# A change to a kernel

A Trainium2 kernel in raw Bass. Each change is traced through the code before it is run; then its result is given, and at the end why.

## The inputs

From the reference program:

~~~python
kernel_name = 'mk_flamingo_gated_d2_seqx_r8_3d5a85'
~~~

The reference program's inputs, by name, type and shape:

~~~text
x: float32 [4, 512, 128]
ctx_1024: float32 [4, 77, 128]
g_xattn: float32 [2]
g_ffn: float32 [2]
L0_xattn_ln_l_w: float32 [128]
L0_xattn_ln_l_b: float32 [128]
L0_xattn_ln_c_w: float32 [128]
L0_xattn_ln_c_b: float32 [128]
L0_xattn_Wq: float32 [128, 1024]
L0_xattn_Wkv: float32 [128, 2048]
L0_xattn_Wo: float32 [1024, 128]
L0_xattn_bo: float32 [128]
L0_ffn_gate_w: float32 [16, 128]
L0_ffn_gate_b: float32 [16]
L0_ffn_We1: float32 [16, 128, 64]
L0_ffn_be1: float32 [16, 64]
L0_ffn_We2: float32 [16, 64, 128]
L0_ffn_be2: float32 [16, 128]
L0_ffn_We3: float32 [16, 128, 64]
L0_ffn_be3: float32 [16, 64]
L0_ffn_ws1: float32 [128, 128]
L0_ffn_bs1: float32 [128]
L0_ffn_ws2: float32 [128, 128]
L0_ffn_bs2: float32 [128]
L0_ffn_ws3: float32 [128, 128]
L0_ffn_bs3: float32 [128]
L1_ffn_Wg: float32 [128, 8]
L1_ffn_alpha: float32 [8]
L1_ffn_ln_w: float32 [8, 128]
L1_ffn_ln_b: float32 [8, 128]
L1_ffn_fc1_w: float32 [8, 128, 512]
L1_ffn_fc1_b: float32 [8, 512]
L1_ffn_fc2_w: float32 [8, 512, 128]
L1_ffn_fc2_b: float32 [8, 128]
~~~

## The kernel

This version passes the check below. Parts that the changes do not touch are left out, as marked.

~~~python
from contextlib import ExitStack
import concourse.bass as bass
from concourse import mybir
ALU = mybir.AluOpType
ACT = mybir.ActivationFunctionType
AX = mybir.AxisListType
F32 = mybir.dt.float32
U32 = mybir.dt.uint32
F32R = mybir.dt.float32r
P = 128
B, N, D = 4, 512, 128
S = 77
# ... lines 13 to 17 left out
E1, F1 = 8, 512
# ... lines 19 to 43 left out
def build(nc, a, out, stage=9):
    ctx = ExitStack()
    with ctx:
# ... lines 47 to 50 left out
        def part(name, region, words, shape):
            return nc.alloc_sbuf_tensor_at(name, shape, F32R, offset=at[region] + 4 * words)
        def sem(name):
            return ctx.enter_context(nc.semaphore(name))
# ... lines 55 to 58 left out
        T2 = sb("T2", [P, W, P])
# ... lines 60 to 63 left out
        ident = sb("ident", [P, P])
# ... lines 65 to 88 left out
        fc1 = R2[:, 0:E1 * F1].rearrange("p (e f) -> p e f", e=E1)
        fc2 = R1[:, 0:4096].rearrange("p (e f d) -> p e f d", e=E1, f=4)
# ... lines 91 to 109 left out
        def r4(shape_free, dt=F32, parts=P):
# ... lines 111 to 119 left out
            if len(shape_free) > 1:
                v = v.rearrange(f"p ({names}) -> p {names}", **{f"a{k}": q for k, q in enumerate(shape_free)})
            return v
        pr = r4([W, E0])
        scr = r4([W, E0])
        t4 = r4([9, W * 4])
        beat = r4([W, 4, 4])
        beat2 = r4([W, 4, 4])
        top = r4([W, 8])
        topi = r4([W, 8], U32)
        topf = r4([W, 8])
        oh1 = r4([W, E0])
        oh2 = r4([W, E0])
        comb = r4([W, E0])
        small = r4([6, W])
        low = sb("low", [P, 4, 4])
        iota_e = sb("iota_e", [P, E0])
        from_last = sb("from_last", [P, E1])
        def rounded(name, shape):
            return sb(name + "_words", shape), part(name, name + "_words", 0, shape)
        combT_words, combT = rounded("combT", [P, N * B])
        sel0_words, sel0 = rounded("sel0", [P, E0 // 2, P])
        sel1_words, sel1 = rounded("sel1", [P, E1, P])
        be2_hi_words, be2_hi = rounded("be2_hi", [P, D])
        be2_lo_words, be2_lo = rounded("be2_lo", [P, D])
        Av = A[:, :, :].rearrange("p b n -> p (b n)")
        def slots(region, lo, n):
            return region[:, lo:lo + n * N].rearrange("p (s n) -> p s n", s=n)
        silu = slots(Av, 0, 3)
        glu = slots(Av, 3 * N, 3)
        A_hi = part("A_hi", "R1", 0, [P, B, HS])
        A_lo = part("A_lo", "A", 0, [P, B, HS])
        latb_lo = part("latb_lo", "Y", 0, [P, B, P])
        latb = Y[:, B:2 * B, :]
        glu_hi = part("glu_hi", "A", 6 * N, [P, 3, N])
        glu_lo = part("glu_lo", "R4", 0, [P, 3, N])
        we1_hi = part("we1_hi", "R3", 0, [P, E0, F0])
        we3_hi = part("we3_hi", "R3", E0 * F0, [P, E0, F0])
        we2_hi = part("we2_hi", "R3", 2 * E0 * F0, [P, E0 // 2, D])
        ws1_hi, ws2_hi, ws3_hi = (part(f"ws{k + 1}_hi", "R3", 3 * E0 * F0 + k * D, [P, D]) for k in range(3))
        we1_lo, we3_lo = (part(f"{k}_lo", k, 0, [P, E0, F0]) for k in ("we1", "we3"))
        we2_lo = part("we2_lo", "we2", 0, [P, E0 // 2, D])
# ... lines 162 to 167 stand in the diff
        fc2_lo = part("fc2_lo", "R1", 0, [P, E1, 4, D])
        x1_hi = part("x1_hi", "Y", 0, [P, W, P])
        x1_lo = part("x1_lo", "Y2", 0, [P, W, P])
        gelu = slots(R3, 0, 4)
        yt = slots(R3, 4 * N, 2)
        cbs = slots(R3, 6 * N, 2)
        gelu_hi = part("gelu_hi", "R4", 0, [P, 4, N])
        gelu_lo = part("gelu_lo", "R4", 4 * N, [P, 4, N])
        b1c = sb("b1c", [P, E1 * 4])
        R3o = [0]
        def r3(*shape_free, parts=P):
            n = 1
            for q in shape_free:
                n *= q
            v = R3[0:parts, R3o[0]:R3o[0] + n]
            R3o[0] += n
            if len(shape_free) > 1:
                names = " ".join(f"a{k}" for k in range(len(shape_free)))
                v = v.rearrange(f"p ({names}) -> p {names}", **{f"a{k}": q for k, q in enumerate(shape_free)})
            return v
        Dt = r3(NR, ROWW)
        mh = r3(NR, ROWW)
        du = r3(NR, CW)
        codes = r3(64)
        rows_up = r3(S + 1)
        rows_down = r3(S + 1)
        picked = r3(2, ROWW)
        found = r3(64)
        bb2 = r3(2 * W)
        R4o[0] = 0
        Rh = r4([NR + 1, ROWW + 1])
        Dsk = r4([NR, ROWW])
        V = r4([NR, ROWW])
        cand = r4([2 * CW + 2])
        won = r4([2 * CW + 2])
        mirror = r4([ROWW])
        cross = r4([12, 1])
        bbS = r4([B, 2, 2, G16])
        R4o[0] = 8 * N
        same, pick1, pick2, rest, comb1 = (r4([W, E1]) for _ in range(5))
        best1, best2, first1, first2, gap, half_tanh, share1, share2, ratio = (r4([W]) for _ in range(9))
# ... lines 209 to 212 left out
        unskew = du.rearrange("p t w -> p (t w)")[:, 0:(NR + 1) * G16].rearrange("p (i c) -> p i c", c=G16)
        def strided(ap, off, *dims):
            return bass.AP(ap.tensor, ap.offset + off, [list(ap.ap[0])] + [list(d) for d in dims])
        jj1 = sb("jj1", [P, CW])
        jj2 = sb("jj2", [P, ROWW])
        keys = sb("keys", [P, 2 * CW + 2])
        own_chunk = sb("own_chunk", [P, G16])
        one_row = sb("one_row", [P, W])
        steps_w = sb("steps_w", [P, ROWW])
        pc = sb("pc", [P, 24])
        (pl, is_down, is_up, m16, kc, m15, sgn, cc, c64a, c64b, sgn2, k64, gbase, ubase, first, block_last, off, hB, last_col,
         q0, q1, c64e) = (pc[:, n:n + 1] for n in range(22))
        jrow = sb("jrow", [S, N])
        vcol = sb("vcol", [S, 2, B])
        Mb = R3[0:S, 0:4 * N].rearrange("p (b n) -> p b n", b=B)
        away = R4[0:S, 0:4 * N].rearrange("p (b n) -> p b n", b=B)
        span = sb("span", [S, 2, B])
        aligned = T1[:, :, :].rearrange("p w n -> p (w n)")
        vq = sb("vq", [S, 4, B])
        vd = sb("vd", [S, 2, B])
        PS = ctx.enter_context(nc.psum_tensor("PS", [P, 8, 512], F32))
        def bank(k, n=512, parts=P, lo=0):
            return PS[0:parts, k, lo:lo + n]
        in_x, in_ctx, in_rows, in_wkv, in_wq, in_wo, in_small, in_e0, in_fc1, in_fc2 = map(sem, [
            "in_x", "in_ctx", "in_rows", "in_wkv", "in_wq", "in_wo", "in_small", "in_e0", "in_fc1", "in_fc2"])
        const0, consts, sel_ready, dve_consts = map(sem, ["const0", "consts", "sel_ready", "dve_consts"])
        ln_math, ln_var, ln_sqrt, ln_shift, ln_dve, ln_act = map(sem, [
            "ln_math", "ln_var", "ln_sqrt", "ln_shift", "ln_dve", "ln_act"])
        t_done, t_evac = map(sem, ["t_done", "t_evac"])
        blocks_done, blocks_act, blocks_dve = map(sem, ["blocks_done", "blocks_act", "blocks_dve"])
        prep_done, prep_act, prep_dve, misc_act, misc_dve = map(sem, [
            "prep_done", "prep_act", "prep_dve", "misc_act", "misc_dve"])
        lat_slot, b_slot, score_done, exp_done, softmax_step, pt_done, pt_free, pv_done, pv_free = map(sem, [
            "lat_slot", "b_slot", "score_done", "exp_done", "softmax_step", "pt_done", "pt_free", "pv_done", "pv_free"])
        logits_done, route, route_exp, combT_done, comb_hi, comb_lo = map(sem, [
            "logits_done", "route", "route_exp", "combT_done", "comb_hi", "comb_lo"])
        in_ln_c, ln_c_done, ln_c_out = map(sem, ["in_ln_c", "ln_c_done", "ln_c_out"])
        be2_split = sem("be2_split")
        b1_done, b1_out, fc1_scaled = map(sem, ["b1_done", "b1_out", "fc1_scaled"])
        up0, silu0, glu0, cb0, scaled0, glu_hi_done, glu_lo_done, down0, acc0 = map(sem, [
# ... lines 253 to 259 stand in the diff
        dtw_init, row_done, pre_done = map(sem, ["dtw_init", "row_done", "pre_done"])
        bb_step, bb_done, bbT_done, bbT_out, dtw_consts = map(sem, [
            "bb_step", "bb_done", "bbT_done", "bbT_out", "dtw_consts"])
        cross_step, choice_step, marked, passed, unskewed = map(sem, [
            "cross_step", "choice_step", "marked", "passed", "unskewed"])
        back, vcol_done, mask_done, al_done = map(sem, ["back", "vcol_done", "mask_done", "al_done"])
        up1, gelu1, cb1, cbs1, gelu_hi_done, gelu_lo_done, down1, y1_used, acc1 = map(sem, [
            "up1", "gelu1", "cb1", "cbs1", "gelu_hi_done", "gelu_lo_done", "down1", "y1_used", "acc1"])
        al_out, al_turned = map(sem, ["al_out", "al_turned"])
        t_hi = sem("t_hi")
        stored = sem("stored")
        T_LAT, T_X1, T_E0, T_X2, T_E1, T_OUT = range(6)
        block = ctx.enter_context(nc.Block())
        xv = a["x"].rearrange("b (c w) d -> (b c) w d", w=W)
        ov = out.rearrange("b (c w) d -> (b c) w d", w=W)
        N_ROWS_DMA = len(COL) + 1
# ... lines 276 to 282 stand in the diff
            lo, hi = COST_BANKS[k]
            return bank(2 + k, (hi - lo) * S).rearrange("p (w i) -> p w i", i=S)
        def cost_rows_down(k):
            lo, hi = COST_BANKS[k]
            return strided(bank(2 + k), S - 1, [S, hi - lo], [-1, NR])
        def cost_out(k):
            lo, hi = COST_BANKS[k]
            return Dt[:, :, lo:hi].rearrange("p i w -> p w i")
        def token_blocks(eng_copy, g):
            src = bank(g % 2).rearrange("p (w b k h) -> p w b k h", w=4, b=B, h=2)
            ins = None
            for h in range(2):
                eng_copy(strided(Av, (16 * h + 4 * g) * P, [P, 4], [C, B], [1, G16]), src[:, :, :, :, h])
                ins = eng_copy(strided(Av, (31 - 16 * h - 4 * g) * P + G16, [-P, 4], [C, B], [1, G16]),
                               src[:, :, :, :, h])
            return ins
        def skewed(c, up):
            p0 = c if up else 2 * G16 - 1 - c
            n = (NR - c) * ROWW
            dst, src = (q.rearrange("p t w -> p (t w)") for q in (Dsk, Dt))
            def part_of(ap, word):
                row = list(ap.ap[0])[0]
                return bass.AP(ap.tensor, ap.offset + p0 * row + word, [[2 * G16 * row, B], [1, n]])
            return part_of(dst, c * ROWW), part_of(src, 0)
        B_GROUPS = [range(0, 4), range(4, 8), range(8, 10)]
        PT_BANKS = [0, 1, 7]
        COMB_BANKS = [2, 5, 6, 7]
        LN_CTX, LN_LAT, LN_E0, LN_DTW, LN_G1 = range(5)
        LN_BY_ACT = [w for w in range(W) if w % 3 == 1]
        LN_BY_DVE = [w for w in range(W) if w % 3 != 1]
        def ln_wait(eng, k, w=W - 1):
            if k == LN_LAT:
                eng.wait_ge(ln_dve, B + w + 1)
                return
            eng.wait_ge(ln_dve, B + W + len(LN_BY_DVE) * (k - LN_E0) + sum(q <= w for q in LN_BY_DVE))
            if w > 0:
                eng.wait_ge(ln_act, len(LN_BY_ACT) * (k - LN_E0) + sum(q <= w for q in LN_BY_ACT))
        SPLIT0 = [(w[:, :], w_hi[:, :], w_lo[:, :])
                  for w, w_hi, w_lo in ((ws1, ws1_hi, ws1_lo), (ws3, ws3_hi, ws3_lo), (ws2, ws2_hi, ws2_lo))]
        SPLIT0 += [(w[:, :, :], w_hi[:, :, :], w_lo[:, :, :])
                   for w, w_hi, w_lo in ((we1, we1_hi, we1_lo), (we3, we3_hi, we3_lo), (we2, we2_hi, we2_lo))]
# ... lines 324 to 344 left out
        def _(sp):
            sp.dma_start(cn[:, :, :], a["ctx_1024"].rearrange("b s d -> s b d")).then_inc(in_ctx, 16)
            for k, name in enumerate(("L0_xattn_ln_c_w", "L0_xattn_ln_c_b")):
# ... lines 348 to 377 left out
            sp.dma_start(fc1, a["L1_ffn_fc1_w"].rearrange("e d f -> d e f")).then_inc(in_fc1, 16)
            sp.dma_start(fc2, a["L1_ffn_fc2_w"].rearrange("e (f i) d -> i e f d", i=P)).then_inc(in_fc2, 16)
# ... lines 380 to 388 left out
        def _(g):
            g.memset(ident[:, :], 0.0).then_inc(const0, 1)
# ... lines 391 to 393 left out
            g.affine_select(out=ident[:, :], in_=ident[:, :], compare_op=ALU.not_equal, fill=1.0, base=0,
# ... lines 395 to 420 left out
            def lat_copy(n, b, j):
# ... lines 422 to 425 left out
                g.tensor_tensor(latb_lo[:, j, :], latb[:, j, :], latb_hi[:, j, :].bitcast(F32), ALU.subtract
# ... lines 427 to 430 left out
            def A_low(b):
                g.wait_ge(A_hi_done, b + 1)
                g.tensor_tensor(A_lo[:, b, :], A[:, b, :], A_hi[:, b, :].bitcast(F32), ALU.subtract).then_inc(A_lo_done, 1)
# ... lines 434 to 458 left out
            for n, (w, w_hi, w_lo) in enumerate(SPLIT0):
                g.wait_ge(w0_hi, n + 1)
                g.tensor_tensor(w_lo, w, w_hi.bitcast(F32), ALU.subtract).then_inc(w0_lo, 1)
            for k in range(4):
# ... lines 463 to 465 left out
                g.tensor_tensor(x0_lo[:, r, :], T1[:, r, :], x0_hi[:, r, :].bitcast(F32), ALU.subtract).then_inc(x0_lo_done, 1)
            g.wait_ge(be2_split, 2)
            g.wait_ge(sel_ready, 9)
            g.tensor_tensor(be2_lo[0:E0, :], be2[0:E0, :], be2_hi[0:E0, :].bitcast(F32), ALU.subtract).then_inc(be2_split, 1)
# ... lines 470 to 494 left out
            made(g.tensor_scalar(sgn2, is_down, -4.0, 2.0, ALU.mult, ALU.add))
            made(g.tensor_scalar(off, is_down, 2.0 * N + 2.0, 0.0, ALU.mult, ALU.add))
            all_made()
            made(g.tensor_tensor(kc, pl, m16, ALU.add))
            made(g.tensor_scalar(hB, is_up, 4096.0, 0.0, ALU.mult, ALU.add))
            made(g.tensor_scalar(q0, is_up, 0.25, 0.0, ALU.mult, ALU.add))
            made(g.tensor_scalar(q1, is_down, 0.25, 0.0, ALU.mult, ALU.add))
            all_made()
            made(g.tensor_tensor(cc, kc, sgn, ALU.mult))
            made(g.tensor_scalar(k64, kc, 64.0, 0.5, ALU.mult, ALU.add))
            all_made()
            made(g.tensor_tensor(cc, cc, m15, ALU.add))
            made(g.tensor_scalar(gbase, is_down, 64.0, k64, ALU.mult, ALU.add))
            made(g.tensor_scalar(ubase, is_down, 62.0, k64, ALU.mult, ALU.add))
            all_made()
            made(g.tensor_scalar(c64b, cc, 64.0, 2.0, ALU.mult, ALU.add))
            made(g.tensor_scalar(c64a, cc, 64.0, 1.0, ALU.mult, ALU.add))
            made(g.tensor_scalar(c64e, cc, 64.0, 64.0, ALU.mult, ALU.add))
            made(g.tensor_scalar(first, cc, 0.0, BIG, ALU.is_gt, ALU.mult))
            made(g.tensor_scalar(block_last, cc, G16 - 1.0, BIG, ALU.is_equal, ALU.mult))
            made(g.tensor_scalar(keys[:, 2 * CW + 1:2 * CW + 2], gbase, 1.0, 0.0, ALU.mult, ALU.add))
            made(g.tensor_scalar(gbase, gbase, 1.0, 0.5, ALU.mult, ALU.add))
            made(g.tensor_scalar(ubase, ubase, 1.0, 1.5, ALU.mult, ALU.add))
            all_made()
            made(g.tensor_scalar(jj2[:, 0:CW], steps_w[:, 0:CW], 2.0, c64b, ALU.mult, ALU.add))
            made(g.tensor_scalar(jj1[:, :], steps_w[:, 0:CW], 2.0, c64a, ALU.mult, ALU.add))
            made(g.tensor_scalar(jj2[:, CW:ROWW], block_last, 1.0, -1.0, ALU.mult, ALU.add))
            made(g.tensor_scalar(keys[:, 0:ROWW], steps_w[:, :], sgn2, gbase, ALU.mult, ALU.add))
            made(g.tensor_scalar(keys[:, ROWW:2 * CW + 1], steps_w[:, 0:CW], sgn2, ubase, ALU.mult, ALU.add))
            made(g.tensor_scalar(own_chunk[:, :], steps_w[:, 0:G16], cc, 1.0, ALU.is_equal, ALU.mult))
            made(g.tensor_scalar(one_row[:, :], steps_w[:, 0:W], kc, 1.0, ALU.is_equal, ALU.mult))
            all_made()
            made(g.tensor_tensor(keys[:, CW:ROWW], keys[:, CW:ROWW], q0, ALU.add))
            made(g.tensor_tensor(keys[:, 0:1], keys[:, 0:1], q1, ALU.add))
            assert dc[0] == N_DTW_CONSTS, dc[0]
            g.wait_ge(ln_dve, B + W + len(LN_BY_DVE) * (LN_DTW - LN_E0) + 1)
            var, rstd = lnw[:, 5, :], lnw[:, 10, :]
            g.tensor_tensor(bb2[:, 0:W], var, rstd, ALU.mult).then_inc(bb_step, 1)
            g.wait_ge(bb_step, 1)
            g.tensor_tensor(bb2[:, 0:W], bb2[:, 0:W], rstd, ALU.mult).then_inc(bb_step, 1)
            g.wait_ge(bb_step, 2)
# ... lines 536 to 558 stand in the diff
            v.sem_inc(glu0, 3)
            v.sem_inc(gelu_lo_done, 4)
            v.sem_inc(y1_used, 2)
            def col(name, k=0):
                return cols[:, COL[name] + k:COL[name] + k + 1]
            m = [0]
            def ln_step(ins):
                ins.then_inc(ln_math, 1)
                m[0] += 1
            def ln_so_far():
                v.wait_ge(ln_math, m[0])
            def ln_statistics(k, src, n, ready, forms, parts=P):
                for w in range(n):
                    ready(w)
                    ins = v.bn_stats(stats[0:parts, w, :], src[:, w, :])
                ln_step(ins)
                ln_so_far()
                q = lnw[0:parts, :, 0:n]
                st = stats[0:parts, 0:n, :]
                v.tensor_tensor(q[:, 1, :], st[:, :, 1], st[:, :, 4], ALU.subtract)
                v.tensor_tensor(q[:, 0, :], st[:, :, 1], st[:, :, 4], ALU.add)
                ln_step(v.tensor_tensor(q[:, 2, :], st[:, :, 2], st[:, :, 5], ALU.add))
                ln_so_far()
                ln_step(v.scalar_tensor_tensor(out=q[:, 4, :], in0=q[:, 1, :], scalar=0.25, in1=q[:, 1, :],
                                               op0=ALU.mult, op1=ALU.mult))
                v.tensor_scalar(q[:, 3, :], q[:, 0, :], 0.5, None, ALU.mult)
                ln_so_far()
                ln_step(v.scalar_tensor_tensor(out=q[:, 5, :], in0=q[:, 2, :], scalar=1.0 / D, in1=q[:, 4, :],
                                               op0=ALU.mult, op1=ALU.add))
                ln_so_far()
                f = len(forms)
                for i, (scale, shift) in enumerate(forms):
                    ins = v.tensor_scalar(q[:, 6 + i, :], q[:, 5, :], scale, shift, ALU.mult, ALU.add)
                ins.then_inc(ln_var, 1)
                var, root, rstd = q[:, 6:6 + f, :], q[:, 8:8 + f, :], q[:, 10:10 + f, :]
                v.wait_ge(ln_sqrt, k + 1)
                ln_step(v.reciprocal(rstd, root))
                ln_so_far()
                ln_step(v.scalar_tensor_tensor(out=root, in0=rstd, scalar=-0.5, in1=var, op0=ALU.mult, op1=ALU.mult))
                ln_so_far()
# ... lines 599 to 602 left out
            def ln_apply(src, dst, ws, i=0, parts=P):
# ... lines 604 to 606 left out
                for w in ws:
                    v.tensor_scalar(dst[:, w, :], src[:, w, :], lnw[0:parts, 3, w:w + 1],
                                    lnw[0:parts, 10 + i, w:w + 1], ALU.subtract, ALU.mult).then_inc(ln_dve, 1)
            ONE_NORM = [(1.0, EPS)]
            TWO_NORMS = [(1.0 + EPS, EPS * EPS)]
            def add_back(k, groups=range(4)):
                for g in groups:
                    v.wait_ge(t_done, 4 * k + g + 1)
# ... lines 615 to 623 left out
            for g in range(4):
                v.wait_ge(t_done, 4 * T_LAT + g + 1)
# ... lines 626 to 645 left out
            def attention(b, last):
# ... lines 647 to 652 left out
                v.tensor_scalar(T2[:, :, bass.ds(b * C, C)], bank(6).rearrange("p (w c) -> p w c", w=W),
# ... lines 654 to 689 left out
            def comb_low_group(order, g, k, n):
                v.wait_ge(comb_hi, order + 1)
                r = slice(N * g, N * g + N)
                v.tensor_tensor(combT[LO:LO + n, r], bank(k, parts=n), combT[0:n, r].bitcast(F32), ALU.subtract
                                ).then_inc(comb_lo, 1)
            def comb_low(layer, n):
                for g, k in enumerate(COMB_BANKS):
# ... lines 697 to 705 left out
            did(v.tensor_tensor(scr, lg, per_token(small[:, 0, :], E0), ALU.subtract))
# ... lines 707 to 757 left out
            def block0(b, last):
                for u in range(9):
# ... lines 760 to 766 left out
                    v.tensor_tensor(glu_lo[:, u % 3, :], glu[:, u % 3, :], glu_hi[:, u % 3, :].bitcast(F32),
                                    ALU.subtract).then_inc(glu_lo_done, 1)
# ... lines 769 to 773 left out
            def last_block_added(w):
                if w == 0:
                    add_back(T_X2, range(3))
                if w == 12:
                    add_back(T_X2, [3])
                v.wait_ge(t_evac, 4 * T_X2 + w // 4 + 1)
# ... lines 780 to 831 left out
            def rises(n):
                lo, hi = CHOICE[n]
                v.tensor_tensor(rise[:, lo:hi, 0:CW], V[:, lo:hi, 1:ROWW], V[:, lo:hi, 0:CW], ALU.subtract
# ... lines 835 to 912 left out
            for n, t in enumerate(range(NR - 1, -1, -1)):
# ... lines 914 to 939 left out
            v.tensor_tensor(vd[:, :, :], vd[:, :, :], down, ALU.subtract).then_inc(vcol_out, 1)
# ... lines 941 to 943 left out
            v.scalar_tensor_tensor(out=span[:, 0, :], in0=vcol[:, 0, :], scalar=-1.0, in1=vcol[:, 1, :],
                                   op0=ALU.mult, op1=ALU.subtract).then_inc(vcol_out, 1)
            v.tensor_tensor(span[:, 1, :], vcol[:, 1, :], vcol[:, 0, :], ALU.subtract).then_inc(vcol_out, 1)
            v.wait_ge(vcol_out, 6)
            for b in range(B):
                v.wait_ge(away_done, b + 1)
                v.tensor_scalar(Mb[:, b, :], away[:, b, :], span[:, 1, b:b + 1], None, ALU.is_le).then_inc(mask_done, 1)
# ... lines 951 to 960 left out
            high_halves(T_E1, T2, x1_hi)
            def gelu_low(b, u):
                n = 32 * b + u
                v.wait_ge(gelu_hi_done, n + 1)
                v.tensor_tensor(gelu_lo[:, u % 4, :], gelu[:, u % 4, :], gelu_hi[:, u % 4, :].bitcast(F32),
                                ALU.subtract).then_inc(gelu_lo_done, 1)
# ... lines 967 to 1000 left out
            did(v.tensor_tensor(gap, best1, best2, ALU.subtract))
# ... lines 1002 to 1055 left out
            def block_out(g):
                v.wait_ge(t_done, 4 * T_OUT + g + 1)
# ... lines 1058 to 1067 left out
        def _(s):
# ... lines 1069 to 1093 left out
            s.activation(ln_c[:, :], bank(6, 2), ACT.Copy).then_inc(ln_c_out, 1)
            for n in range(N_PREP):
                if BY_ACT[n]:
                    s.wait_ge(prep_done, n + 1)
                    if n == I_CT:
                        s.activation(cT[:, :, :], bank(2 + n % 4, B * S).rearrange("p (b s) -> p b s", b=B), ACT.Copy,
# ... lines 1100 to 1104 left out
                    else:
                        prep_out(n, lambda o, i: s.activation(o, i, ACT.Copy)).then_inc(prep_act, 1)
# ... lines 1107 to 1109 left out
                if n >= I_BT and n < I_B and (n - I_BT) % 3 == 2 and b < B:
# ... lines 1111 to 1113 left out
                    s.activation(A_hi[:, b, :], A[:, b, :], ACT.Copy).then_inc(A_hi_done, 1)
# ... lines 1115 to 1120 left out
            def exps(n, jj):
                s.wait_ge(pt_done, 3 * n + 3)
                h0 = 0
                for k, nh in enumerate(SCORE_HEADS):
# ... lines 1125 to 1128 left out
            def weights_out(n, b, j):
                for g in range(3):
# ... lines 1131 to 1135 left out
                    if g < 2:
                        s.activation(PT[:, k0:k0 + 4, P * j:P * j + P], src, ACT.Copy).then_inc(pt_free, 1)
                    else:
                        s.activation(PT[:, 8, P * j:P * j + P], src[:, 0, :], ACT.Copy)
                        s.activation(PT[0:KC[9], 9, P * j:P * j + P], src[0:KC[9], 1, :], ACT.Copy).then_inc(pt_free, 1)
# ... lines 1141 to 1150 left out
            def t_copy(k, dst):
                for g in range(4):
                    s.wait_ge(t_done, 4 * k + g + 1)
                    s.activation(dst[:, 4 * g:4 * g + 4, :], bank(g % 2).rearrange("p (w n) -> p w n", w=4),
                                 ACT.Copy).then_inc(t_evac, 1)
            s.wait_ge(in_e0, 16 * 8)
            for w, w_hi, _ in SPLIT0:
                s.activation(w_hi, w, ACT.Copy).then_inc(w0_hi, 1)
            s.wait_ge(sel_ready, 9)
            for k in (0, LO):
                s.activation(be2_hi[k:k + E0, :], be2[k:k + E0, :], ACT.Copy).then_inc(be2_split, 1)
# ... lines 1162 to 1164 left out
            def comb_high_group(order, g, k, n):
                s.wait_ge(combT_done, order + 1)
                s.activation(combT[0:n, N * g:N * g + N], bank(k, parts=n), ACT.Copy).then_inc(comb_hi, 1)
            def comb_high(layer, n):
                for g, k in enumerate(COMB_BANKS):
# ... lines 1170 to 1180 left out
            def glu_high(b, u):
# ... lines 1182 to 1187 left out
                s.activation(glu_hi[:, u % 3, :], glu[:, u % 3, :], ACT.Copy).then_inc(glu_hi_done, 1)
            def block0(b, last):
# ... lines 1190 to 1196 left out
                s.activation(T2[:, bass.ds(4 * b, 4), :], bank(6).rearrange("p (w n) -> p w n", w=4), ACT.Identity,
# ... lines 1198 to 1205 left out
            with s.Fori(0, B - 1) as b:
                block0(b, False)
            block0(B - 1, True)
            bring(ACT.Sqrt)
            ln_root(LN_DTW)
            ln_apply(LN_DTW, X, Y)
            def half(g):
                s.wait_ge(blocks_done, g + 1)
                token_blocks(lambda o, i: s.activation(o, i, ACT.Copy), g).then_inc(blocks_act, 1)
            half(0)
            s.wait_ge(bbT_done, 1)
            bbT = bank(7, P, lo=256).rearrange("p (b k h) -> p b h k", b=B, h=2)
            s.activation(bbS[:, :, :, 0, :], bbT, ACT.Copy, scale=is_up)
            for h in range(2):
                ins = s.activation(bbS[:, :, h, 1, :], bbT[:, :, 1 - h, :], ACT.Copy, scale=is_down)
            ins.then_inc(bbT_out, 1)
            half(2)
            def rows_up_to(k):
                s.wait_ge(cost_mm, k + 1)
                s.activation(cost_out(k), cost_bank(k)[:, :, 0:NR], ACT.Copy, scale=is_up).then_inc(cost_up, 1)
            def root(k):
                lo, hi = COST_BANKS[k]
                s.wait_ge(cost_down, k + 1)
                s.activation(Dt[:, :, lo:hi], Dt[:, :, lo:hi], ACT.Sqrt).then_inc(cost_sqrt, 1)
            rows_up_to(0)
            for k in range(1, len(COST_BANKS)):
                rows_up_to(k)
                root(k - 1)
            root(len(COST_BANKS) - 1)
            s.wait_ge(dtw_init, 1)
            s.wait_ge(cost_sqrt, len(COST_BANKS))
            for c in range(G16):
                s.dma_start(*skewed(c, False)).then_inc(skew[c], 16)
            s.wait_ge(b1_done, 1)
            for e in range(E1):
                s.activation(fc1[:, e, :], fc1[:, e, :], ACT.Copy, scale=cols[:, COL["ln_w"] + e:COL["ln_w"] + e + 1]
                             ).then_inc(fc1_scaled, 1)
            for e in range(E1):
                s.wait_ge(fc1_scaled, e + 1)
                s.activation(fc1_hi[:, e, :], fc1[:, e, :], ACT.Copy).then_inc(fc_hi, 1)
# ... lines 1246 to 1251 stand in the diff
            for b in range(B):
                s.wait_ge(al_done, b + 1)
                s.activation(aligned[:, N * b:N * b + N], bank(3 + b), ACT.Copy).then_inc(al_out, 1)
            bring(ACT.Sqrt)
            ln_root(LN_G1, 2)
            ln_apply(LN_G1, X, Y2, 1)
            t_copy(T_E1, T2)
            bring(ACT.Gelu_apprx_tanh)
            def gelu_unit(b, u):
                n = 32 * b + u
                s.wait_ge(up1, n + 1)
                s.wait_ge(gelu_lo_done, n + 1)
                s.activation(gelu[:, u % 4, :], bank(u % 4), ACT.Gelu_apprx_tanh, bias=b1c[:, u:u + 1]).then_inc(gelu1, 1)
            def gelu_high(b, u):
                n = 32 * b + u
                s.wait_ge(gelu1, n + 5)
                s.wait_ge(down1, n + 1)
                s.activation(gelu_hi[:, u % 4, :], gelu[:, u % 4, :], ACT.Copy).then_inc(gelu_hi_done, 1)
            s.wait_ge(b1_out, 1)
            for u in range(32):
                gelu_unit(0, u)
                gelu_high(0, u)
                if u == 1:
                    s.wait_ge(route, R_COMB0 + R_GAP1)
                    s.activation(half_tanh, gap, ACT.Tanh, scale=0.5).then_inc(route_exp, 1)
                if u == 6:
                    comb_high_group(4, 0, 7, E1)
                if u - 1 in COMB_AT:
                    g = COMB_AT[u - 1]
                    comb_high_group(4 + g, g, 6 + ((u - 1) // 4 + 1) % 2, E1)
            with s.Fori(1, B) as b:
                for u in range(32):
                    gelu_unit(b, u)
                    gelu_high(b, u)
        @block.tensor
        def _(pe):
            pe.sem_inc(pt_done, 12)
            pe.sem_inc(pv_done, 1)
            pe.sem_inc(down0, 3)
            pe.sem_inc(down1, 4)
            def t_set(k, src, ready, after=None):
                for g in range(4):
# ... lines 1294 to 1296 left out
                    for w in range(4 * g, 4 * g + 4):
                        ready(w)
                        ins = pe.transpose(bank(g % 2, P, lo=P * (w % 4)), src[:, w, :], ident[:, :])
                    ins.then_inc(t_done, 1)
# ... lines 1301 to 1304 left out
            def warm(n, k=7):
                for _ in range(n):
                    pe.matmul(bank(k, P), ident[:, :], ident[:, :], start=True, stop=True)
# ... lines 1308 to 1317 left out
            def transpose_comb_group(src, g, k, n):
                for q in range(4):
                    ins = pe.transpose(bank(k, P, n, P * q), src[:, 4 * g + q, 0:n], ident[:, :])
# ... lines 1321 to 1334 left out
            for b in range(B):
                ins = pe.transpose(bank(2, S, lo=S * b), cn[:, b, :], ident[0:S, 0:S])
            ins.then_inc(prep_done, 1)
            pe.wait_ge(in_ln_c, 32)
            pe.transpose(bank(6, 2), ln_c_rows[:, :], ident[0:2, 0:2]).then_inc(ln_c_done, 1)
            pe.wait_ge(ln_dve, B)
            for b in range(B):
                ins = pe.transpose(bank(3, S, lo=S * b), cln[:, b, :], ident[0:S, 0:S])
# ... lines 1343 to 1349 left out
            for g in range(2):
                k = item(I_WQ + g)
                for q in range(4):
                    ins = pe.transpose(bank(k, P, lo=P * q), wq[:, P * (4 * g + q):P * (4 * g + q + 1)], ident[:, :])
# ... lines 1354 to 1356 left out
            pe.transpose(bank(k, NROWS), rows[:, :], ident[0:NROWS, 0:NROWS])
            pe.transpose(bank(k, E0, lo=NROWS), gate_rows[:, :], ident[0:E0, 0:E0]).then_inc(prep_done, 1)
# ... lines 1359 to 1373 left out
            for b in range(B):
                for g, ks in enumerate(B_GROUPS):
                    k = item(I_B + 3 * b + g)
                    for q in ks:
                        ins = pe.transpose(bank(k, P, KC[q], P * (q % 4)), BT[:, b, P * q:P * q + KC[q]], ident[:, :])
                    ins.then_inc(prep_done, 1)
            have(N_PREP - 1)
            def split_product(dst, w_hi, w_lo, x_hi, x_lo, start=True, stop=True, before_last=None):
                pe.matmul(dst, w_lo, x_hi, start=start, stop=False)
                pe.matmul(dst, w_hi, x_lo, start=False, stop=False)
                if before_last is not None:
                    pe.wait_ge(*before_last)
                return pe.matmul(dst, w_hi, x_hi, start=False, stop=stop)
            def scores(n, b, jj):
                pe.wait_ge(lat_slot, n + 1)
                h0 = 0
                for k, nh in enumerate(SCORE_HEADS):
# ... lines 1391 to 1400 left out
            def transpose_weights(n, j):
                pe.wait_ge(softmax_step, 4 * n + 4)
                for g, ks in enumerate(B_GROUPS):
                    pe.wait_ge(pt_free, 3 * n + g + 1)
                    for q in ks:
                        ins = pe.transpose(bank(PT_BANKS[g], P, KC[q], P * (q % 4)),
                                           Et[:, j, P * q:P * q + KC[q]], ident[:, :])
                    ins.then_inc(pt_done, 1)
            def attention(b, last):
# ... lines 1410 to 1416 left out
                for q, kc in enumerate(KC):
# ... lines 1418 to 1427 left out
            t_set(T_X1, T2, lambda w: None)
# ... lines 1429 to 1441 left out
            def block0(b, last):
                cols_b = bass.ds(b * N, N)
                for u in range(9):
# ... lines 1445 to 1447 left out
                    if u == 0:
                        pe.wait_ge(comb_lo, 4)
# ... lines 1450 to 1469 left out
            for g, k in enumerate(COMB_BANKS):
                transpose_comb_group(comb, g, k, E0)
            pe.wait_ge(comb_lo, 2)
# ... lines 1473 to 1478 left out
            t_set(T_X2, T2, lambda w: pe.wait_ge(acc0, 2 + w // 4))
# ... lines 1480 to 1488 left out
                context_squares(k)
            for g in range(4):
                if g < 2:
                    pe.wait_ge(t_evac, 4 * T_X2 + g + 3)
                else:
                    pe.wait_ge(blocks_act if g == 2 else blocks_dve, 1)
                for w in range(4 * g, 4 * g + 4):
                    ln_wait(pe, LN_DTW, w)
                    ins = pe.transpose(bank(g % 2, P, lo=P * (w % 4)), Y[:, w, :], ident[:, :])
                ins.then_inc(blocks_done, 1)
                if g == 1:
                    pe.wait_ge(bb_done, 1)
                    for b in range(B):
                        ins = pe.matmul(PS[C * b:C * b + C, 7, 256:256 + P], bb2, ident[:, :], start=True, stop=True)
                    ins.then_inc(bbT_done, 1)
            pe.wait_ge(bbT_out, 1)
            context_squares(5)
            pe.wait_ge(dtw_consts, N_DTW_CONSTS)
            for k, (lo, hi) in enumerate(COST_BANKS):
                for h in range(2):
                    w0, w1 = max(lo, W * h), min(hi, W * h + W)
                    if w0 >= w1:
                        continue
                    for b in range(B):
                        pe.matmul(PS[C * b:C * b + C, 2 + k, S * (w0 - lo):S * (w1 - lo)],
                                  bbS[C * b:C * b + C, b, h, :, :].rearrange("p d k -> p (d k)"),
                                  one_row[C * b:C * b + C, w0 - W * h:w1 - W * h].unsqueeze(2).to_broadcast(
                                      [C, w1 - w0, S]),
                                  start=False, stop=False)
            pe.wait_ge(blocks_act, 2)
            pe.wait_ge(blocks_dve, 2)
            for k, (lo, hi) in enumerate(COST_BANKS):
                for w in range(lo, hi):
                    for b in range(B):
                        ins = pe.matmul(PS[C * b:C * b + C, 2 + k, S * (w - lo):S * (w - lo) + S],
                                        TQ[:, w, C * b:C * b + C], cT[:, b, :], start=False, stop=(w == hi - 1))
                ins.then_inc(cost_mm, 1)
            pe.wait_ge(in_fc1, 16)
            for e in range(E1):
                for f in range(4):
# ... lines 1529 to 1534 stand in the diff
            by_side = ident[:, :].rearrange("p (b d k) -> p b d k", b=B, d=2)
            for n, (x, d) in enumerate(((rows_up[:, 0:S], 0), (rows_down[:, 0:S], 1),
                                        (rows_up[:, 1:S + 1], 0), (rows_down[:, 1:S + 1], 1))):
                ins = pe.matmul(bank(2, B * G16, S, lo=B * G16 * n).rearrange("p (b k) -> p b k", b=B), x,
                                by_side[:, :, d, :], start=True, stop=True)
            ins.then_inc(vcol_done, 1)
# ... lines 1541 to 1546 stand in the diff
            for k in range(4):
                if k > 1:
                    pe.wait_ge(al_used, k - 1)
                for w in range(4 * k, 4 * k + 4):
                    tokens = aligned.rearrange("p (n w) -> p w n", w=W)[:, w, :]
                    ins = pe.transpose(bank(k % 2, P, lo=P * (w % 4)), tokens, ident[:, :])
                ins.then_inc(al_turned, 1)
            warm(48)
            t_set(T_E1, Y2, normed(LN_G1), logits(T_E1, T2, wg1[:, :], E1))
            pe.wait_ge(x1_lo_done, 1)
            def up_unit1(b, u, before_last=None):
# ... lines 1558 to 1565 stand in the diff
                split_product(bank(u % 4), fc1_hi[:, e, f], fc1_lo[:, e, f], x_hi, x_lo, before_last=before_last
                              ).then_inc(up1, 1)
            def transpose_out(g):
                pe.wait_ge(gelu1, 32 * B + g + 1)
                for w in range(4 * g, 4 * g + 4):
                    ins = pe.transpose(bank(g, P, lo=P * (w % 4)), T1[:, w, :], ident[:, :])
                ins.then_inc(t_done, 1)
            def spread(b, e):
                pe.matmul(bank(6 + e % 2), sel1[:, e, :], combT[:, bass.ds(b * N, N)],
                          start=True, stop=True).then_inc(cb1, 1)
            def block1(b, first=False, last=False):
                for u in range(32):
                    e, f = u // 4, u % 4
                    if last and u > 29:
                        transpose_out(u - 30)
                    free = (y1_used, E1 * b + e + 1) if f == 0 else None
                    if not (last and u > 29):
                        up_unit1(b, u + 2, free)
                    if first and u == 5:
                        pe.wait_ge(route, R_COMB0 + R_L1)
                        transpose_comb_group(comb1, 0, 7, E1)
                    if first and u == 7:
                        pe.wait_ge(comb_lo, 5)
                        spread(0, 0)
                        spread(0, 1)
                    if first and u in COMB_AT:
                        pe.wait_ge(cbs1, e)
                        transpose_comb_group(comb1, COMB_AT[u], 6 + (e + 1) % 2, E1)
                    if f == 0 and not (first and e < 2):
                        if first and u - 3 in COMB_AT:
                            pe.wait_ge(comb_lo, 4 + COMB_AT[u - 3] + 1)
                        spread(b, e)
                    pe.wait_ge(gelu_lo_done, 32 * b + u + 5)
                    split_product(bank(4 + e % 2), fc2_hi[:, e, f, :], fc2_lo[:, e, f, :], gelu_hi[:, f, :],
                                  gelu_lo[:, f, :], start=(f == 0), stop=(f == 3)).then_inc(down1, 1)
            pe.wait_ge(t_evac, 4 * T_E1 + 3)
            pe.wait_ge(t_hi, 4 + 3)
            up_unit1(0, 0)
            pe.wait_ge(t_evac, 4 * T_E1 + 4)
            pe.wait_ge(t_hi, 4 + 4)
            up_unit1(0, 1)
            block1(0, first=True)
            pe.wait_ge(x1_lo_done, 4)
            with pe.Fori(1, B - 1) as b:
                block1(b)
            block1(B - 1, last=True)
            transpose_out(2)
            pe.wait_ge(acc1, 7 * B)
            transpose_out(3)
_INS = ["x", "ctx_1024", "g_xattn", "g_ffn",
        "L0_xattn_ln_l_w", "L0_xattn_ln_l_b", "L0_xattn_ln_c_w", "L0_xattn_ln_c_b", "L0_xattn_Wq", "L0_xattn_Wkv",
        "L0_xattn_Wo", "L0_xattn_bo", "L0_ffn_gate_w", "L0_ffn_gate_b", "L0_ffn_We1", "L0_ffn_be1", "L0_ffn_We2",
        "L0_ffn_be2", "L0_ffn_We3", "L0_ffn_be3", "L0_ffn_ws1", "L0_ffn_bs1", "L0_ffn_ws2", "L0_ffn_bs2",
        "L0_ffn_ws3", "L0_ffn_bs3", "L1_ffn_Wg", "L1_ffn_alpha", "L1_ffn_ln_w", "L1_ffn_ln_b", "L1_ffn_fc1_w",
        "L1_ffn_fc1_b", "L1_ffn_fc2_w", "L1_ffn_fc2_b"]
def kernel(**inputs):
    import numpy as _np
    import concourse.bacc as _bacc
    from concourse import mybir as _mybir
    from concourse.bass_utils import run_bass_kernel_spmd as _run
    nc = _bacc.Bacc("TRN2", target_bir_lowering=False, num_devices=1)
    arrays, args = {}, {}
    for name in _INS:
        v = _np.ascontiguousarray(inputs[name])
        arrays[f"in_{name}"] = v
        args[name] = nc.dram_tensor(f"in_{name}", v.shape, _mybir.dt.from_np(v.dtype), kind="ExternalInput").ap()
    out = nc.dram_tensor("out_0", (B, N, D), F32, kind="ExternalOutput").ap()
    build(nc, args, out)
    r = _run(nc, [arrays], core_ids=[0])
    return r.results[0]["out_0"]
~~~

## The check

Each version is built for the chip and then run in the instruction-level simulator with its race detector on. The run must end, and the outputs must be finite and agree with the reference within bounds. A version can fail by a data race, a semaphore race, a deadlock, NaN or inf, wrong values, a read of memory that it has not written, or a refusal by the build. The simulator fills memory that was never written with NaN and refuses most reads of bytes that still belong to an earlier tile.

## Change 1, to the kernel above

~~~diff
--- before.py
+++ after.py
@@ -162,6 +162,7 @@
         ws1_lo, ws2_lo, ws3_lo = (part(f"{k}_lo", k, 0, [P, D]) for k in ("ws1", "ws2", "ws3"))
         x0_hi = part("x0_hi", "Bc", 0, [P, W, P])
         x0_lo = part("x0_lo", "Bc", W * P, [P, W, P])
+        minus_one = part("minus_one", "T2", 0, [P, P])
         fc1_hi = part("fc1_hi", "A", 0, [P, E1, F1])
         fc2_hi = part("fc2_hi", "Bc", 0, [P, E1, 4, D])
         fc1_lo = part("fc1_lo", "R2", 0, [P, E1, F1])
@@ -253,7 +254,8 @@
             "up0", "silu0", "glu0", "cb0", "scaled0", "glu_hi_done", "glu_lo_done", "down0", "acc0"])
         A_hi_done, A_lo_done, lat_part = map(sem, ["A_hi_done", "A_lo_done", "lat_part"])
         w0_hi, w0_lo, x0_lo_done = map(sem, ["w0_hi", "w0_lo", "x0_lo_done"])
-        fc_hi, fc_lo, x1_lo_done = map(sem, ["fc_hi", "fc_lo", "x1_lo_done"])
+        fc_hi, fc_rest, fc_lo, x1_lo_done = map(sem, ["fc_hi", "fc_rest", "fc_lo", "x1_lo_done"])
+        minus_ready = sem("minus_ready")
         cost_mm, cost_up, cost_down, cost_sqrt = map(sem, ["cost_mm", "cost_up", "cost_down", "cost_sqrt"])
         al_used, vcol_out, away_done = map(sem, ["al_used", "vcol_out", "away_done"])
         skew = [sem(f"skew{c}") for c in range(G16)]
@@ -276,7 +278,8 @@
         N_SMALL = 5
         N_CONSTS = 1 + 4
         N_DTW_CONSTS = 40
-        EARLY = 4
+        FC_WORDS = [(fc1[:, e, :], fc1_hi[:, e, :], fc1_lo[:, e, :]) for e in range(E1)]
+        FC_WORDS += [tuple(q[:, e, :, :].rearrange("p f d -> p (f d)") for q in (fc2, fc2_hi, fc2_lo)) for e in range(E1)]
         COMB_AT = {13: 1, 17: 2, 21: 3}
         COST_BANKS = [(0, 6), (6, 12), (12, 18), (18, 24), (24, 30), (30, 32)]
         def cost_bank(k):
@@ -536,23 +539,13 @@
             g.tensor_scalar(bb2[:, 0:W], bb2[:, 0:W], float(D), 0.0, ALU.mult, ALU.add).then_inc(bb_step, 1)
             g.wait_ge(bb_step, 3)
             g.tensor_copy(bb2[:, W:2 * W], strided(bb2, W - 1, [-1, W])).then_inc(bb_done, 1)
-            def weights_low(e):
-                g.wait_ge(fc_hi, e + 1)
-                g.tensor_tensor(fc1_lo[:, e, :], fc1[:, e, :], fc1_hi[:, e, :].bitcast(F32), ALU.subtract).then_inc(fc_lo, 1)
-                g.wait_ge(fc_hi, E1 + e + 1)
-                g.tensor_tensor(fc2_lo[:, e, :, :], fc2[:, e, :, :], fc2_hi[:, e, :, :].bitcast(F32),
-                                ALU.subtract).then_inc(fc_lo, 1)
-            g.wait_ge(mask_done, B)
-            for e in range(EARLY):
-                weights_low(e)
+            g.wait_ge(t_done, 4 * T_X2 + 4)
+            g.tensor_scalar(minus_one[:, :], ident[:, :], -1.0, 0.0, ALU.mult, ALU.add).then_inc(minus_ready, 1)
             for k in range(4):
                 r = slice(4 * k, 4 * k + 4)
                 g.wait_ge(t_evac, 4 * T_E1 + k + 1)
                 g.wait_ge(t_hi, 4 + k + 1)
                 g.tensor_tensor(x1_lo[:, r, :], T2[:, r, :], x1_hi[:, r, :].bitcast(F32), ALU.subtract).then_inc(x1_lo_done, 1)
-            g.wait_ge(comb_lo, 5)
-            for e in range(EARLY, E1):
-                weights_low(e)
         @block.vector
         def _(v):
             v.sem_inc(pv_free, 1)
@@ -1246,6 +1239,9 @@
             s.wait_ge(in_fc2, 16)
             for e in range(E1):
                 s.activation(fc2_hi[:, e, :, :], fc2[:, e, :, :], ACT.Copy).then_inc(fc_hi, 1)
+            for m, (_, _, w_lo) in enumerate(FC_WORDS):
+                s.wait_ge(fc_rest, m + 1)
+                s.activation(w_lo, bank(3 + m % 4), ACT.Copy).then_inc(fc_lo, 1)
             for b in range(B):
                 s.wait_ge(vcol_out, 6)
                 s.activation(away[:, b, :], jrow[:, :], ACT.Abs, bias=span[:, 0, b:b + 1]).then_inc(away_done, 1)
@@ -1529,6 +1525,13 @@
                     ins = pe.matmul(bank(1, 1, lo=4 * e + f), fc1[:, e, P * f:P * f + P],
                                     cols[:, COL["ln_b"] + e:COL["ln_b"] + e + 1], start=True, stop=True)
             ins.then_inc(b1_done, 1)
+            pe.wait_ge(minus_ready, 1)
+            for m, (w, w_hi, _) in enumerate(FC_WORDS):
+                pe.wait_ge(fc_hi, m + 1)
+                if m >= 4:
+                    pe.wait_ge(fc_lo, m - 3)
+                pe.matmul(bank(3 + m % 4), ident[:, :], w, start=True, stop=False)
+                pe.matmul(bank(3 + m % 4), minus_one[:, :], w_hi, start=False, stop=True).then_inc(fc_rest, 1)
             pe.wait_ge(back, NR - 7)
             warm(24)
             pe.wait_ge(unskewed, 3)
@@ -1541,6 +1544,8 @@
             warm(20)
             for b in range(B):
                 pe.wait_ge(mask_done, b + 1)
+                if b == 0:
+                    pe.wait_ge(fc_lo, 2 * E1)
                 pe.matmul(bank(3 + b), cn[:, b, :], Mb[:, b, :], start=True, stop=True).then_inc(al_done, 1)
             pe.wait_ge(al_out, B)
             pe.wait_ge(b1_out, 1)
@@ -1558,8 +1563,6 @@
                 n = 32 * b + u
                 if u > 31:
                     b, u = b + 1, u - 32
-                if u % 4 == 0:
-                    pe.wait_ge(fc_lo, 2 * (u // 4) + 2)
                 e, f = u // 4, slice(P * (u % 4), P * (u % 4) + P)
                 x_hi, x_lo = (q[:, bass.ds(4 * b, 4), :].rearrange("p w n -> p (w n)") for q in (x1_hi, x1_lo))
                 pe.wait_ge(gelu1, n + 1)
~~~

### Trace

1. Hunks in diff order.
- Line 162: new F32R view `minus_one` [P, P] over the first 128 words of region `T2`.
- Line 253: new semaphores `fc_rest` and `minus_ready`.
- Line 276: `EARLY` goes; `FC_WORDS` holds 16 triples (w, w_hi, w_lo): eight for fc1, then eight for fc2, each [P, 512].
- Line 536, GpSimd: `weights_low` and its waits on `fc_hi`, `mask_done` and `comb_lo` go. A wait on `t_done` and the write of `minus_one` come in.
- Line 1246, ACT: 16 copies from banks 3..6 into `w_lo`, incrementing `fc_lo`.
- Line 1529, PE: 16 pairs of matmuls into banks 3..6, incrementing `fc_rest`.
- Line 1541, PE: a wait `fc_lo >= 16` before the `bank(3 + b)` alignment matmuls.
- Line 1558, PE: the `fc_lo` wait inside `up_unit1` goes.

2. Write of `minus_one`. `T2` holds the layer-0 result, which `t_set(T_X2, T2, ...)` transposes. T_X2 = 3, so GpSimd waits `t_done >= 16`, which is the increment on the last transpose of group 3. The Trainium skill states that MATMULs complete in program order, so all 16 reads of `T2` are over. The writers of `T2` (attention, block0) come before these transposes through `acc0`. The next visible write is `t_copy(T_E1, T2)` on ACT, after ACT's own 16 waits on `fc_rest`, the last of which is 16. Every read of `minus_one` is then complete. `high_halves(T_E1, T2, x1_hi)` and the logits read `T2` only after that copy. Could a DTW buffer use `T2` in between? The shown ones are in R3, R4, T1 (`aligned`), A (`token_blocks`) or own tensors; lines 209 to 212, where `rise` probably stands, are left out. No printed line shows a clash.

3. Legality of `minus_one`. GpSimd reads `ident` in SBUF and writes SBUF, with no PSUM operand. The output is F32R, as in the existing `latb_lo` subtraction. The values are -1 and 0, exact in any rounded form. PE reads it after `minus_ready >= 1`, and there is one increment.

4. Values. Matmul one is `ident.T @ w` with both operands F32 and `start=True`. Matmul two is `minus_one.T @ w_hi` with both F32R and `start=False`. Each matmul has matching operand dtypes, K = 128, M = 128, N = 512, and fills exactly one 2 KiB bank. The sum is w - w_hi, the same residual as the removed subtraction. Is the F32 product exact? Each output is one weight times 1 plus zeros; the Trainium skill does not say how fp32 passes are split, but the kernel already relies on F32 identity products such as `bb2` against `ident`. The residual is rounded to F32R on the ACT write, as `w_lo` was on GpSimd. The weights are finite inputs, so 0 times w adds no NaN.

5. Shapes. `fc2[:, e, :, :]` is [P, 4, 128], dense, and `p f d -> p (f d)` gives 512 words. `fc1[:, e, :]` is [P, 512]. The bank is [P, 512]. All agree. `FC_WORDS` stands after the definitions of all six views.

6. In-place overlay. `fc1_lo` is region R2 at 0, the same bytes as `fc1`; `fc2_lo` is R1 at 0, the same bytes as `fc2`. ACT overwrites slice m after `s.wait_ge(fc_rest, m + 1)`. That increment is on the second matmul of the pair, and the first, which read w, completed earlier in PE order. The other reader of fc1 is the b1 matmul, which precedes the pairs on PE and was already closed by `b1_done` before the scaling. ACT's reads for `w_hi` finished before PE passed `fc_hi >= m + 1`, hence before `fc_rest`. This closes.

7. Reads on PE. At m = 0 PE waits `fc_hi >= 1`: `fc1_hi[0]` is written, and it was made after `fc1_scaled >= 1`, so w is the scaled slice. At m = 8 it waits 9: the first `fc2_hi`, written after `in_fc2`. At m = 15 it waits 16. The increments of `fc_hi` are in ACT's FIFO order, 8 + 8 = 16.

8. Bank reuse within the loop. m = 0..3 use banks 3, 4, 5, 6. m = 4 uses bank 3 and waits `fc_lo >= 1`, the copy of m = 0. m = 9 uses bank 4 and waits `fc_lo >= 6`, the copy of m = 5. m = 15 uses bank 6 and waits 12, the copy of m = 11. Each is exactly the previous reader of that bank. ACT reads bank 3 + m % 4 only after the pair is complete, so there is no collision on a bank.

9. Earlier users of banks 3..6. The cost banks are 2..7, read by ACT `rows_up_to` and by the `cost_down` producer. PE enters after `fc_hi >= 1`. ACT reaches that increment only after `s.wait_ge(cost_sqrt, len(COST_BANKS))`, and each root waits `cost_down`. So both kinds of reads are over. `b1` lies in bank 1, `warm` in bank 7 and the vcol product in bank 2: disjoint from 3..6.

10. Later users. `bank(3 + b)` for b = 0..3 is the same four banks. The wait `fc_lo >= 16` at b = 0 says all 16 ACT copies are done, so `start=True` on bank 3 is ordered, and the rest follow on the same queue. A second question is the removed wait in `up_unit1`, whose highest value was 2 * 7 + 2 = 16. The b == 0 wait precedes every `up_unit1` and `block1` on PE, including the fc2_lo reads, so it covers them.

11. Deadlock. ACT finishes all of `fc_hi` before its first `fc_rest` wait. PE at m needs `fc_lo >= m - 3`, which needs `fc_rest` of m - 4 only; ACT at m needs PE at m. No cycle. PE needs `minus_ready`: GpSimd's predecessors are constants, `ln_dve` for LN_DTW and `bb_step`; `bb_done` was already required by PE. `t_done >= 16` was reached earlier on PE. ACT's away loop needs `vcol_out`, and DVE gets there after `vcol_done`, which PE issues after the pairs. ACT does not wait for `vcol_out` until its 16 copies are done, so PE is free to reach it. ACT issues its half of the skew DMAs before all of this.

12. Removed GpSimd waits. `mask_done` and `comb_lo` only guarded `weights_low`, as far as the remaining lines show. `x1_lo` writes `Y2` rows after `t_evac` and `t_hi` of its own group, whose transposes have read those `Y2` rows. It reads `T2` after the same evacuation. PE still waits `x1_lo_done` 1 and then 4. No reader of the old GpSimd `fc_lo` order remains printed.

13. Semaphore races. `fc_lo` has one incrementer (ACT), `fc_rest` one (PE), and `minus_ready` one (GpSimd). All waits are thresholds on single ordered streams with no clear. The loop name `m` on ACT and PE does not touch DVE's `m = [0]`, which is in another function. Two more semaphores fit, judged from the printed name lists. No SBUF is added, because `minus_one` is an overlay.

14. Weighing. No fault was found in the printed lines. The riskiest new access is the `minus_one` write into `T2`, closed by `g.wait_ge(t_done, 4 * T_X2 + 4)` before it and by ACT's `fc_rest` waits ahead of `t_copy(T_E1, T2)`. The remaining risk is a left-out user of `T2` in the DTW phase. The forecast is a pass.

Verdict before the run: it passes the check (chance of passing: 82 in 100).

### Result

The version failed with a data race.

~~~text
RaceCondition: Single-core race (core 0)
READ(x1_lo_79) without proper synchronization with prior op WRITE(x1_lo_79) which is Pool instruction #143, but this READ is only synchronized with Pool instructions through #142.
Prior Instruction I-443 :  PL TensorTensor wait:S[t_hi]>=6 out=[dt.float32r@x1_lo_79_set+512:[[2048, 128], [1, 512]]] in=[dt.float32@T2_set+512:[[2048, 128], [1, 512]], dt.float32@x1_hi_78_set+512:[[2048, 128], [1, 512]]] op=AluOpType.subtract  update:S[x1_lo_done]++1
Current Instruction I-5497 :  PE Matmult out=[dt.float32@PS_set:[[4096, 128], [1, 512]]] in=[dt.float32r@x1_lo_79_set+512:[[2048, 128], [1, 512]], dt.float32r@fc1_hi_74_set:[[4096, 128], [1, 128]]] start_tensor_calc=False stop_tensor_calc=False tile_size=(128, 128) tile_position=(0, 0) 
~~~

## Trying a fix

The message pairs the Pool write of `x1_lo` at word 512 (#143, waiting `t_hi` >= 6, so k = 1, rows 4 to 7) with a PE matmul of `x1_lo` and `fc1_hi` at word 0; PE has ordered Pool only through #142, group 0. In `block1(0, first=True)`, u = 30 calls `up_unit1(0, 32)`, which turns into b = 1, u = 0. Only `x1_lo_done` >= 1 precedes it; the wait for 4 stands after that block. The removed `fc_lo` wait in `up_unit1` had covered this: counts above 8 came from Pool after all four `x1_lo` writes. Now ACT increments `fc_lo`. Units 32 and 33 both need group 1 before their matmuls; waiting for 4 at u = 30 serves both and later blocks, without holding back units 0 to 31.

~~~diff
--- before.py
+++ after.py
@@ -1584,4 +1584,6 @@
                     free = (y1_used, E1 * b + e + 1) if f == 0 else None
                     if not (last and u > 29):
+                        if first and u == 30:
+                            pe.wait_ge(x1_lo_done, 4)
                         up_unit1(b, u + 2, free)
                     if first and u == 5:
@@ -1609,5 +1611,4 @@
             up_unit1(0, 1)
             block1(0, first=True)
-            pe.wait_ge(x1_lo_done, 4)
             with pe.Fori(1, B - 1) as b:
                 block1(b)
~~~

The moved wait precedes units 32 and 33 on PE and, by queue order, every later block, so all four `x1_lo` groups are written before their reads. No cycle arises: Pool's four writes need only `t_evac` and `t_hi`, whose final counts PE already awaits before unit 0. No buffer or semaphore is added. What remains is a second ordering that the removed Pool increments supplied, hidden behind this late race; no printed line shows one. Chance of passing: 90 in 100.

The patched version passed the check.

The run confirms that the moved wait removes the reported race, and the check found no second one; the patched version was not run on a chip. It cures the fault. Units 32 and 33 read only group 1, so a count of 2 would do for them; 4 also serves the later blocks. The forecast's "already awaits before unit 0" is false for `t_hi` by the printed lines: its final count is awaited before unit 1, which still precedes the moved wait.

## Why change 1 failed

The rule, from the message and the code: a read on one engine needs a wait that implies the other engine's write. Before the change, unit 16, issued at `u` = 14, waited `fc_lo` >= 10, and so protected the prefetch long before the wrap. The ordering is missing on a chip too, where the Trainium skill calls engines independent. The message shows the missing order; it does not show stale data.

The trace in hindsight. Step 12 went wrong. It recorded "PE still waits `x1_lo_done` 1 and then 4" without placing the 4 against the first read of a later block, and then said "No reader of the old GpSimd `fc_lo` order remains printed". Step 10 tested the removed `up_unit1` wait only for the weights that `fc_lo` names, and did not ask what else the GpSimd count implied, so its "so it covers them" is false for `x1_lo`. Step 14 then placed the remaining risk in a left-out user of `T2`, while the fault stood in printed lines.

Both were open to a reader: `up_unit1(b, u + 2, free)` with the index wrap and `bass.ds(4 * b, 4)` gives the rows, and the removed GpSimd code shows `weights_low` for `range(EARLY, E1)` after the `x1_lo` loop. Step 13's statement that each semaphore it names has one incrementer holds, but it says nothing about this lost order. The `minus_one` and bank steps, 2 and 8 to 10 on the banks, are not contradicted by the result, and the patched version passed with those lines unchanged.

To carry over. When a semaphore's increments move to another engine or its wait is removed, list every earlier read and write on the old engine that the old threshold also ordered, and find for each one that still matters another wait that orders it. Where a loop prefetches, run its last trips through the index wrap and check that each wait stands before the prefetched read.
